# A change to a kernel

A Trainium2 kernel in Tile. Each change is traced through the code before it is run; then its result is given, and at the end why.

## The inputs

The reference program's inputs, by name, type and shape:

~~~text
x: float32 [2, 1024, 256]
cond_2048: float32 [2, 512]
cond_1024: float32 [2, 256]
mask_BxS_ik0: int32 [2, 1024]
mask_BxS_ff1: float32 [2, 1024]
L0_cond_ln_g: float32 [256]
L0_cond_ln_b: float32 [256]
L0_cond_ada_w: float32 [768, 512]
L0_cond_ada_b: float32 [768]
L0_cond_in_proj_w: float32 [1024, 256]
L0_cond_conv_w: float32 [512, 4]
L0_cond_conv_b: float32 [512]
L0_cond_x_proj_w: float32 [96, 512]
L0_cond_dt_proj_w: float32 [512, 64]
L0_cond_dt_proj_b: float32 [512]
L0_cond_A_log: float32 [512, 16]
L0_cond_D_param: float32 [512]
L0_cond_out_proj_w: float32 [256, 512]
L1_cond_norm1_g: float32 [256]
L1_cond_norm1_b: float32 [256]
L1_cond_norm2_g: float32 [256]
L1_cond_norm2_b: float32 [256]
L1_cond_Wx: float32 [512, 256]
L1_cond_bx: float32 [512]
L1_cond_Wz: float32 [512, 256]
L1_cond_bz: float32 [512]
L1_cond_Wf: float32 [256, 512]
L1_cond_bf: float32 [256]
L1_cond_Wada: float32 [768, 512]
L1_cond_bada: float32 [768]
L1_cond_Wc1: float32 [512, 512]
L1_cond_bc1: float32 [512]
L1_cond_Wc2: float32 [512, 512]
L1_cond_bc2: float32 [512]
L1_cond_Wdbc1: float32 [96, 512]
L1_cond_Wdt1: float32 [512, 64]
L1_cond_bdt1: float32 [512]
L1_cond_Alog1: float32 [512, 16]
L1_cond_Dp1: float32 [512]
L1_cond_Wdbc2: float32 [96, 512]
L1_cond_Wdt2: float32 [512, 64]
L1_cond_bdt2: float32 [512]
L1_cond_Alog2: float32 [512, 16]
L1_cond_Dp2: float32 [512]
L2_cond_norm_scale: float32 [256]
L2_cond_norm_bias: float32 [256]
L2_cond_Wq: float32 [256, 256]
L2_cond_bq: float32 [256]
L2_cond_Wk: float32 [256, 256]
L2_cond_bk: float32 [256]
L2_cond_Wv: float32 [256, 256]
L2_cond_bv: float32 [256]
L2_cond_film_emb_W: float32 [512, 512]
L2_cond_film_emb_b: float32 [512]
L2_cond_film_norm_scale: float32 [256]
L2_cond_film_norm_bias: float32 [256]
L2_cond_film_out_W: float32 [256, 256]
L2_cond_film_out_b: float32 [256]
L3_cond_norm_w: float32 [256]
L3_cond_norm_b: float32 [256]
L3_cond_q_w: float32 [256, 256]
L3_cond_q_b: float32 [256]
L3_cond_k_w: float32 [256, 256]
L3_cond_k_b: float32 [256]
L3_cond_v_w: float32 [256, 256]
L3_cond_v_b: float32 [256]
L3_cond_emb_w: float32 [512, 512]
L3_cond_emb_b: float32 [512]
L3_cond_sb_norm_w: float32 [256]
L3_cond_sb_norm_b: float32 [256]
L3_cond_out_w: float32 [256, 256]
L3_cond_out_b: float32 [256]
~~~

## The kernel

This version passes the check below. Parts that the changes do not touch are left out, as marked.

~~~python
from contextlib import ExitStack
import concourse.bass as bass
import concourse.tile as tile
from concourse import mybir
from concourse._compat import with_exitstack
from concourse.bass import ts
from concourse.bass_utils import run_bass_kernel_spmd
from concourse.masks import make_identity
F32 = mybir.dt.float32
I32 = mybir.dt.int32
AF = mybir.ActivationFunctionType
ALU = mybir.AluOpType
AX = mybir.AxisListType
B, T, D, DI, N, R = 2, 1024, 256, 512, 16, 64
H, DH = 16, 16
P = 128
NT = T // P
NS, DS = 4, 32
NK = N // NS
EPS = 1e-5
NEG = -1e30
_COLS = {}
_NCOLS = 0
for _name, _n in (
    ("ln_g0", 2), ("ln_b0", 2), ("ada_b0", 4), ("conv_w", 16), ("conv_b", 4),
    ("dt_b0", 4), ("D0", 4), ("Alog0", 64),
    ("n2g", 2), ("n2b", 2), ("bx", 4), ("bz", 4), ("bc1", 4), ("bc2", 4),
    ("dt_b1", 4), ("dt_b2", 4), ("D1", 4), ("D2", 4), ("Alog1", 64), ("Alog2", 64),
    ("ng2", 2), ("nb2", 2), ("bk2", 2), ("emb_b2", 4), ("fg2", 2), ("fb2", 2),
    ("ng3", 2), ("nb3", 2), ("bq3", 4), ("bk3", 4), ("emb_b3", 4), ("fg3", 2), ("fb3", 2),
    ("mask3", 16),
):
    _COLS[_name] = (_NCOLS, _n)
    _NCOLS += _n
_ROWS = {n: i for i, n in enumerate(("bf1", "bq2", "bv2", "bo2", "bv3", "bo3"))}
@with_exitstack
def kernel_body(ctx: ExitStack, tc: tile.TileContext, a: dict, out: bass.AP):
    nc = tc.nc
# ... lines 39 to 54 stand in the diff
        return hbp.tile([P, T], F32, tag="hb", name="hb_t")
    def dbuf(shape, name):
        return dram.tile(list(shape), F32, tag=name, name=name)
    cols = const.tile([P, _NCOLS], F32, tag="cols", name="cols")
    nc.sync.dma_start(cols, a["cols"])
    cT = const.tile([P, 4, B], F32, tag="cT", name="cT")
    nc.sync.dma_start(cT, a["condT"])
    mcol_i = const.tile([P, B * NT], I32, tag="mcol_i", name="mcol_i")
    nc.sync.dma_start(mcol_i, a["mask_i_cols"])
    ident = const.tile([P, P], F32, tag="ident", name="ident")
    make_identity(nc, ident)
    ones = const.tile([1, P], F32, tag="ones", name="ones")
    nc.gpsimd.memset(ones, 1.0)
    eps = const.tile([P, 1], F32, tag="eps", name="eps")
    nc.gpsimd.memset(eps, EPS)
    one = const.tile([P, 1], F32, tag="one", name="one")
    nc.gpsimd.memset(one, 1.0)
# ... lines 72 to 85 left out
    fold = const.tile([P, DS], F32, tag="fold", name="fold")
    for j in range(NS):
        nc.gpsimd.tensor_copy(
            fold[j * DS : (j + 1) * DS, :], ident[j * DS : (j + 1) * DS, j * DS : (j + 1) * DS]
        )
    keep = const.tile([P, B * NT], F32, tag="keep", name="keep")
    nc.vector.tensor_scalar(keep, mcol_i, 1.0, None, ALU.not_equal)
    def col(name, i=0, n=1):
        at, size = _COLS[name]
        assert i + n <= size
        return cols[:, at + i : at + i + n]
    def row(name):
        t = small.tile([1, D], F32, tag="row", name="row", bufs=1)
        nc.sync.dma_start(t, a["rows"][:, ts(_ROWS[name], D)])
        return t
    negA = []
    for i in range(3):
        t = const.tile([P, 64], F32, tag=f"negA{i}", name=f"negA{i}")
        nc.scalar.activation(t, col(f"Alog{i}", 0, 64), AF.Exp)
        nc.vector.tensor_scalar_mul(t, t, -1.0)
        negA.append(t)
    sc = const.tile([P, 4, B], F32, tag="sc", name="sc")
    nc.scalar.activation(sc, cT, AF.Silu)
    def small_t(shape, tag, bufs=2):
        return small.tile(list(shape), F32, tag=tag, name=tag, bufs=bufs)
    def load_k(name, width):
        tiles = []
        for k in range(4):
            t = abuf((P, width))
            nc.sync.dma_start(t, a[name][ts(k, P), :])
            tiles.append(t)
        return tiles
    def cond_cols(w, bias, n):
        o = const.tile([P, n, B], F32, tag=f"cc_{bias}", name=f"cc_{bias}")
        ps = bank()
        for c in range(n):
            for k in range(4):
                nc.tensor.matmul(
                    ps[:, c * B : (c + 1) * B], w[k][:, ts(c, P)], sc[:, k, :],
                    start=(k == 0), stop=(k == 3),
                )
        nc.vector.tensor_tensor(
            o, ps[:, : n * B].rearrange("p (c b) -> p c b", b=B),
            col(bias, 0, n).unsqueeze(2).to_broadcast([P, n, B]), ALU.add,
        )
        return o
    def cond_rows(w, scb, brow, at, b, name):
        o = const.tile([P, D], F32, tag=name, name=name)
        ps = bank()
        for k in range(4):
            nc.tensor.matmul(
                ps[:, :D], scb[:, k, b, :], w[k][:, at : at + D], start=(k == 0), stop=False
            )
        nc.tensor.matmul(ps[:, :D], ones, brow[:, at : at + D], start=False, stop=True)
        nc.scalar.copy(o, ps[:, :D])
        return o
    def affine(mod, scale_at, shift_at, g, bias, name):
        s = const.tile([P, 2, B], F32, tag=f"{name}s", name=f"{name}s")
        o = const.tile([P, 2, B], F32, tag=f"{name}o", name=f"{name}o")
        for c in range(2):
            nc.vector.tensor_scalar(
                s[:, c, :], mod[:, scale_at + c, :], 1.0, None, ALU.add
            )
            nc.vector.scalar_tensor_tensor(
                o[:, c, :], s[:, c, :], col(bias, c), mod[:, shift_at + c, :], ALU.mult, ALU.add
            )
            nc.vector.tensor_scalar(s[:, c, :], s[:, c, :], col(g, c), None, ALU.mult)
        return s, o
    def spread_cond():
        scb = abuf((P, 4, B, P))
        nc.vector.tensor_copy(scb, sc.unsqueeze(3).to_broadcast([P, 4, B, P]))
        return scb
    cond = {"gate1": [], "s1": [], "o1": []}
    def cond_first():
        w = load_k("ada_w0", 3 * D)
        cond["aff0"] = affine(cond_cols(w, "ada_b0", 4), 2, 0, "ln_g0", "ln_b0", "aff0")
        scb = spread_cond()
        brow = abuf((1, 3 * D))
        nc.sync.dma_start(brow, a["ada_row0"])
        cond["gate0"] = [cond_rows(w, scb, brow, 2 * D, b, f"gate0_{b}") for b in range(B)]
    def cond_later():
        scb = spread_cond()
        brow = abuf((1, 3 * D))
        nc.sync.dma_start(brow, a["ada_row1"])
        w = load_k("ada_w1", 3 * D)
        g1 = abuf((P, 2, D))
        nc.sync.dma_start(g1[:, 0, :], a["norm1_g"].partition_broadcast(P))
        nc.sync.dma_start(g1[:, 1, :], a["norm1_b"].partition_broadcast(P))
        yield
        for b in range(B):
            o = cond_rows(w, scb, brow, 0, b, f"shift1_{b}")
            yield
            s = cond_rows(w, scb, brow, D, b, f"scale1_{b}")
            yield
            cond["gate1"].append(cond_rows(w, scb, brow, 2 * D, b, f"gate1_{b}"))
            t = small_t((P, D), "t")
            nc.gpsimd.tensor_scalar(s, s, 1.0, None, ALU.add)
            nc.gpsimd.tensor_tensor(t, s, g1[:, 1, :], ALU.mult)
            nc.gpsimd.tensor_tensor(o, o, t, ALU.add)
            nc.gpsimd.tensor_tensor(s, s, g1[:, 0, :], ALU.mult)
            cond["s1"].append(s)
            cond["o1"].append(o)
            yield
        for i in (2, 3):
            w = load_k(f"emb_w{i}", 2 * D)
            cond[f"aff{i}"] = affine(
                cond_cols(w, f"emb_b{i}", 4), 0, 2, f"fg{i}", f"fb{i}", f"aff{i}"
            )
            yield
    def weight(name, k, width):
        t = wp.tile([P, k, width], F32, tag=f"w{k * width}", name=f"w_{name}")
        nc.sync.dma_start(t, a[name].rearrange("(k p) m -> p k m", p=P))
        return t
    def weight64(name):
        t = wp.tile([R, DI], F32, tag="dt", name=f"w_{name}")
        nc.sync.dma_start(t, a[name])
# ... lines 202 to 222 stand in the diff
                o[:, j, :], src[:, j, :], AF.Identity,
# ... lines 224 to 237 stand in the diff
        for k in range(n):
            nc.tensor.matmul(
                ps, w[:, k, wat + m * P : wat + (m + 1) * P], src[k][:, ts(ch, 512)],
# ... lines 241 to 246 stand in the diff
        for i in range(2):
            for k in range(n):
                nc.tensor.matmul(
                    ps[:, i, :], src[k][:, ts(2 * t2 + i, P)], w[:, k, :],
                    start=(k == 0), stop=(bias is None and k == n - 1),
                )
            if bias is not None:
                nc.tensor.matmul(ps[:, i, :], ones, bias, start=False, stop=True)
        return ps
    def twice(v, n=2):
        return v.unsqueeze(1).to_broadcast([P, n, D])
    def heads4(w, src):
        pair = [wide() for _ in range(2)]
        for j in range(4):
            r = slice(32 * j, 32 * j + 32)
            nc.tensor.matmul(
                pair[j // 2][:, ts(j % 2, 512)], w(r), src(r), start=True, stop=True
            )
        return pair
    def diag(v, name):
        t = small_t((P, P), name)
        nc.gpsimd.tensor_scalar(t, ident, v, None, ALU.mult)
# ... lines 269 to 327 stand in the diff
                    nc.tensor.matmul(
# ... lines 329 to 418 stand in the diff
        def add(self, *steps):
            self.queue.extend(steps)
        def step(self):
            while self.queue:
                try:
                    next(self.queue[0])
                    return
# ... lines 426 to 513 stand in the diff
            nc.vector.tensor_tensor(xs, xs, ps, ALU.add)
            if last:
                nc.sync.dma_start(
                    out[b, ts(t2, 2 * P), :].rearrange("(t p) d -> p t d", p=P), xs
# ... lines 518 to 527 stand in the diff
        mneg_i = abuf((P, T), I32)
        nc.sync.dma_start(mneg_i, a["mask_i"][b].partition_broadcast(P))
        mneg = abuf()
        nc.vector.tensor_scalar(mneg, mneg_i, 1.0, NEG, ALU.is_equal, ALU.mult)
        kp = [abuf((P, 4, D)) for _ in range(2)]
        for c in range(2):
            kT = abuf()
            for ch in range(2):
                nc.vector.scalar_tensor_tensor(
                    kT[:, ts(ch, 512)], project(w2, D, xn, c, ch), col("bk2", c),
                    mneg[:, ts(ch, 512)], ALU.add, ALU.add,
                )
            mx = small.tile([P, 1], F32, tag="kmx", name="kmx")
            nc.vector.tensor_reduce(mx, kT, AX.X, ALU.max, negate=True)
            sm = small.tile([P, 1], F32, tag="ksm", name="ksm")
            nc.scalar.activation(kT, kT, AF.Exp, bias=mx, accum_out=sm)
            nc.vector.reciprocal(sm, sm)
            nc.vector.tensor_scalar(kT, kT, sm, None, ALU.mult)
            for i in range(2):
                ps = bank()
                for j in range(4):
                    nc.tensor.transpose(ps[:, ts(j, P)], kT[:, ts(4 * i + j, P)], ident)
                nc.scalar.copy(
                    kp[i][:, :, ts(c, P)], ps.rearrange("p (t d) -> p t d", t=4)
                )
        r_bv2 = row("bv2")
        vp = [abuf((P, 4, D)) for _ in range(2)]
        for t2 in range(NT // 2):
            ps = by_position(w2[:, :, 2 * D : 3 * D], xn, t2, r_bv2)
            for i in range(2):
                t = 2 * t2 + i
                nc.vector.tensor_scalar(
                    vp[t // 4][:, t % 4, :], ps[:, i, :],
                    keep[:, b * NT + t : b * NT + t + 1], None, ALU.mult,
                )
        r_bq2 = row("bq2")
        qT = [abuf() for _ in range(2)]
        rq = small.tile([P, NT, H], F32, tag="rq", name="rq")
        for t2 in range(NT // 2):
            ps = by_position(w2[:, :, 0:D], xn, t2, r_bq2)
# ... lines 568 to 570 left out
            q = small.tile([P, 2, D], F32, tag="t2", name="t2")
            qv = q.rearrange("p t (h e) -> p (t h) e", e=DH)
            nc.vector.tensor_tensor(
                qv, pv, mx.unsqueeze(2).to_broadcast([P, 2 * H, DH]), ALU.subtract
            )
            nc.scalar.activation(q, q, AF.Exp)
            rv = rq[:, ts(t2, 2), :].rearrange("p t h -> p (t h)")
            nc.vector.tensor_reduce(rv, qv, AX.X, ALU.add)
            nc.vector.reciprocal(rv, rv)
            ps = bank()
            for c in range(2):
                for i in range(2):
                    nc.tensor.transpose(ps[:, ts(2 * c + i, P)], q[:, i, ts(c, P)], ident)
            for c in range(2):
                nc.scalar.copy(qT[c][:, ts(t2, 256)], ps[:, ts(c, 256)])
        at = small.tile([P, 2, P], F32, tag="at", name="at")
        for c in range(2):
            ps = bank()
            for t in range(NT):
                nc.tensor.matmul(
                    ps[:, :P], vp[t // 4][:, t % 4, ts(c, P)], kp[t // 4][:, t % 4, ts(c, P)],
                    start=(t == 0), stop=(t == NT - 1),
                )
            nc.vector.tensor_tensor(at[:, c, :], ps[:, :P], blk, ALU.mult)
        y = [abuf((P, 4, D)) for _ in range(2)]
        for t2 in range(NT // 2):
            ps = bank()
            for i in range(2):
                for c in range(2):
                    nc.tensor.matmul(
                        ps[:, ts(2 * i + c, P)], qT[c][:, ts(2 * t2 + i, P)], at[:, c, :],
# ... lines 602 to 611 left out
    def layer3(b, xb, w_qk, w_vo):
        xn = normed_channels(xb, "ng3", "nb3")
# ... lines 614 to 618 left out
        for t2 in range(NT // 2):
# ... lines 620 to 630 left out
        for g in range(4):
            qa, ka = abuf(), abuf()
            for ch in range(2):
                nc.scalar.activation(
                    qa[:, ts(ch, 512)], project(w_qk, 0, xn, g, ch), AF.Identity,
                    bias=col("bq3", g),
                )
                ps = bank()
                for k in range(2):
                    nc.tensor.matmul(
                        ps, w_qk[:, k, 512 + g * P : 512 + (g + 1) * P], xn[k][:, ts(ch, 512)],
# ... lines 642 to 644 left out
                nc.scalar.activation(
                    ka[:, ts(ch, 512)], ps, AF.Identity, bias=col("bk3", g)
                )
            mx = abuf((P, NT, P))
            nc.gpsimd.memset(mx, 0.0)
            mh = small.tile([P, NT, 2, 4], F32, tag="mh", name="mh")
            for t in range(NT):
# ... lines 652 to 662 left out
            for ch in range(2):
                ps = bank()
                for t in range(4):
                    nc.tensor.transpose(ps[:, ts(t, P)], mx[:, 4 * ch + t, :], ident)
# ... lines 667 to 669 left out
            def scores(step):
                ch, t = divmod(step, NT)
                return heads4(lambda r: ka[r, ts(t, P)], lambda r: qa[r, ts(ch, 512)])
            yg = abuf()
            ahead = scores(0)
            for step in range(2 * NT):
                ch, t = divmod(step, NT)
                if t == 0:
                    av = bank()
                es = [hb() for _ in range(2)]
                for e, ps in zip(es, ahead):
                    nc.scalar.activation(e, ps, AF.Exp)
                if step + 1 < 2 * NT:
                    ahead = scores(step + 1)
                for j in range(4):
                    nc.tensor.matmul(
                        av[32 * j : 32 * j + 32, :],
                        va[t // 2][:, t % 2, 4 * g + j, :], es[j // 2][:, ts(j % 2, 512)],
                        start=(t == 0), stop=(t == NT - 1),
                    )
                if t == NT - 1:
                    nc.vector.tensor_copy(yg[:, ts(ch, 512)], av)
            ya.append(yg)
        y = [abuf((P, 4, D)) for _ in range(2)]
        for t in range(NT):
            ps = bank()
            for g in range(4):
                nc.tensor.transpose(ps[:, ts(g, P)], ya[g][:, ts(t, P)], ident)
            pv = ps.rearrange("p (h e) -> p h e", e=32)
            rs = small.tile([P, H, 1], F32, tag="rs", name="rs")
            nc.vector.reciprocal(rs, pv[:, :, DH : DH + 1])
            nc.vector.tensor_tensor(
                y[t // 4][:, t % 4, :].rearrange("p (h e) -> p h e", e=DH),
# ... lines 703 to 749 stand in the diff
        xb.append([abuf((P, 4, D)) for _ in range(2)])
        for i in range(2):
            nc.sync.dma_start(xb[b][i], positions(x2[b], i))
        layer2(b, xb[b], w2)
    w_qk = weight("qk_w3", 2, 2 * DI)
    w_vo = weight("vo_w3", 2, 2 * D)
    for b in range(B):
        layer3(b, xb[b], w_qk, w_vo)
def _layout(i):
    import numpy as np
    f = {k: np.asarray(v) for k, v in i.items()}
    def cols(v):
        return v.reshape(-1, P).T
    def cols2(v):
        return v.reshape(-1, P, v.shape[1]).transpose(1, 0, 2).reshape(P, -1)
    def states(v):
        o = v.reshape(DI // DS, DS, NK, NS).transpose(3, 1, 0, 2)
        return o.reshape(P, -1)
    def heads(v, const_at=None):
        o = np.zeros((*v.shape[:-1], H, 32), v.dtype)
        o[..., :DH] = v.reshape(*v.shape[:-1], H, DH)
        if const_at is not None:
            o[..., const_at] = 1.0
        return o.reshape(*v.shape[:-1], H * 32)
    by_name = {
        "ln_g0": cols(f["L0_cond_ln_g"]), "ln_b0": cols(f["L0_cond_ln_b"]),
        "ada_b0": cols(f["L0_cond_ada_b"][: 2 * D]),
        "conv_w": cols2(f["L0_cond_conv_w"]), "conv_b": cols(f["L0_cond_conv_b"]),
        "dt_b0": cols(f["L0_cond_dt_proj_b"]), "D0": cols(f["L0_cond_D_param"]),
        "Alog0": states(f["L0_cond_A_log"]),
        "n2g": cols(f["L1_cond_norm2_g"]), "n2b": cols(f["L1_cond_norm2_b"]),
        "bx": cols(f["L1_cond_bx"]), "bz": cols(f["L1_cond_bz"]),
        "bc1": cols(f["L1_cond_bc1"]), "bc2": cols(f["L1_cond_bc2"]),
        "dt_b1": cols(f["L1_cond_bdt1"]), "dt_b2": cols(f["L1_cond_bdt2"]),
        "D1": cols(f["L1_cond_Dp1"]), "D2": cols(f["L1_cond_Dp2"]),
# ... lines 785 to 794 left out
    rows = {
        "bf1": f["L1_cond_bf"], "bq2": f["L2_cond_bq"], "bv2": f["L2_cond_bv"],
        "bo2": f["L2_cond_film_out_b"], "bv3": f["L3_cond_v_b"], "bo3": f["L3_cond_out_b"],
    }
    arrays = {
        "x": f["x"],
        "condT": f["cond_2048"].T.reshape(4, P, B).transpose(1, 0, 2),
# ... lines 802 to 806 left out
        "ada_w0": f["L0_cond_ada_w"].T, "ada_row0": f["L0_cond_ada_b"][None, :],
        "ada_w1": f["L1_cond_Wada"].T, "ada_row1": f["L1_cond_bada"][None, :],
        "norm1_g": f["L1_cond_norm1_g"], "norm1_b": f["L1_cond_norm1_b"],
        "emb_w2": f["L2_cond_film_emb_W"], "emb_w3": f["L3_cond_emb_w"],
        "in_w": f["L0_cond_in_proj_w"].T, "xp_w0": f["L0_cond_x_proj_w"].T,
        "dt_w0": f["L0_cond_dt_proj_w"].T, "out_w0": f["L0_cond_out_proj_w"].T,
        "xz_w": np.concatenate([f["L1_cond_Wx"].T, f["L1_cond_Wz"].T], axis=1),
        "c1_w": f["L1_cond_Wc1"].T, "c2_w": f["L1_cond_Wc2"].T,
        "xp_w1": f["L1_cond_Wdbc1"].T, "dt_w1": f["L1_cond_Wdt1"].T,
        "xp_w2": f["L1_cond_Wdbc2"].T, "dt_w2": f["L1_cond_Wdt2"].T,
        "f_w": f["L1_cond_Wf"].T,
# ... lines 818 to 837 left out
~~~

## The check

Each version is built for the chip and then run in the instruction-level simulator with its race detector on. The run must end, and the outputs must be finite and agree with the reference within bounds. A version can fail by a data race, a semaphore race, a deadlock, NaN or inf, wrong values, a read of memory that it has not written, or a refusal by the build. The simulator fills memory that was never written with NaN and refuses most reads of bytes that still belong to an earlier tile. Tile gives a tile its slot at its first write; tiles of one tag take their slots in the order in which the code first writes them, while other ready work may be reordered; a deadlock over slots is found when the kernel is built. The race detector takes semaphore waits and drains, with what follows from them, as order. Queue order serves between TensorE's matmuls and transposes, except in the row-tile case below; on another engine it does not order a compute instruction's write after an earlier compute instruction's read, whatever the distance. It also counts as data races, when nothing orders them, two engines on one PSUM bank and 32-partition quadrant, reads included; two matmuls from different row tiles of one tiling mode into one bank and quadrant; and two Pool instructions in which different Q7 cores both read or both write the same 16 partitions, the cores being counted from each operand's start partition. A wait on an engine's compute instruction covers its earlier compute instructions. Most reads of SBUF or PSUM bytes last written under another tensor's name are refused, padding included.

## Change 1, to the kernel above

~~~diff
--- before.py
+++ after.py
@@ -39,16 +39,17 @@
     const = ctx.enter_context(tc.tile_pool(name="const", bufs=1))
     wp = ctx.enter_context(tc.tile_pool(name="wp", bufs=1))
     act = ctx.enter_context(tc.tile_pool(name="act", bufs=13))
-    hbp = ctx.enter_context(tc.tile_pool(name="hbp", bufs=4))
+    hbp = ctx.enter_context(tc.tile_pool(name="hbp", bufs=5))
     small = ctx.enter_context(tc.tile_pool(name="small", bufs=2))
     dram = ctx.enter_context(tc.tile_pool(name="dram", bufs=1, space=bass.MemoryType.DRAM))
-    psA = ctx.enter_context(tc.tile_pool(name="psA", bufs=3, space=bass.MemoryType.PSUM))
     psC = ctx.enter_context(tc.tile_pool(name="psC", bufs=2, space=bass.MemoryType.PSUM))
     home = [act]
     def abuf(shape=(P, T), dtype=F32):
         return home[0].tile(list(shape), dtype, tag="act", name="act_t")
-    def wide():
-        return psA.tile([P, T], F32, tag="wide", name="wide_t")
+    wides = []
+    def wide(tag="wide"):
+        bufs = {"dA": 2, "ys": 1, "wide": 3}[tag]
+        return wides[-1].tile([P, T], F32, tag=tag, name=f"{tag}_t", bufs=bufs)
     def bank():
         return psC.tile([P, 512], F32, tag="bank", name="bank_t")
     def hb():
@@ -202,21 +203,36 @@
         return t
     def positions(src, i):
         return src[ts(i, 512), :].rearrange("(t p) d -> p t d", p=P)
-    def normed(src):
+    def pipe(*pairs):
+        last = None
+        for make, use in pairs:
+            if last is not None:
+                last[0](last[1])
+            last = (use, make())
+            yield
+        last[0](last[1])
+        yield
+    def stats(src):
         mv = small_t((P, 4, 2), "mv", 4)
         for j in range(4):
             st = small_t((P, 6), "st", 4)
             nc.vector.bn_stats(st, src[:, j, :])
             nc.vector.bn_aggr(mv[:, j, :], st)
+        return mv
+    def root(mv):
         r = small_t((P, 4), "rstd", 4)
-        q = small_t((P, 4), "newt", 4)
         nc.scalar.activation(r, mv[:, :, 1], AF.Ln, bias=eps)
         nc.scalar.activation(r, r, AF.Exp, scale=-0.5)
+        return r
+    def refine(mv, r):
+        q = small_t((P, 4), "newt", 4)
         nc.vector.scalar_tensor_tensor(q, mv[:, :, 1], EPS, r, ALU.add, ALU.mult)
         nc.vector.tensor_tensor(q, q, r, ALU.mult)
         nc.vector.tensor_scalar(q, q, -0.5, 1.5, ALU.mult, ALU.add)
         nc.vector.tensor_tensor(r, r, q, ALU.mult)
         nc.vector.scalar_tensor_tensor(q, mv[:, :, 0], -1.0, r, ALU.mult, ALU.mult)
+        return q
+    def scaled(src, r, q):
         o = abuf((P, 4, D))
         for j in range(4):
             nc.scalar.activation(
@@ -224,14 +240,32 @@
                 bias=q[:, j : j + 1], scale=r[:, j : j + 1],
             )
         return o
-    def channels(src, i, dst, func, scale, bias):
-        for c in range(2):
+    def normed(src, res):
+        mvs = []
+        for t in src:
+            mvs.append(stats(t))
+            yield
+        rs = [root(mv) for mv in mvs]
+        yield
+        qs = [refine(mv, r) for mv, r in zip(mvs, rs)]
+        yield
+        for t, r, q in zip(src, rs, qs):
+            res.append(scaled(t, r, q))
+            yield
+    def channels(src, dst, func, scale, bias):
+        def turn(i, c):
             ps = bank()
             for j in range(4):
-                nc.tensor.transpose(ps[:, ts(j, P)], src[:, j, ts(c, P)], ident)
+                nc.tensor.transpose(ps[:, ts(j, P)], src[i][:, j, ts(c, P)], ident)
+            return ps
+        def take(i, c, ps):
             nc.scalar.activation(
                 dst[c][:, ts(i, 512)], ps, func, bias=bias(c), scale=scale(c)
             )
+        return pipe(*(
+            (lambda i=i, c=c: turn(i, c), lambda ps, i=i, c=c: take(i, c, ps))
+            for i in range(2) for c in range(2)
+        ))
     def project(w, wat, src, m, ch):
         ps = bank()
         n = len(src)
@@ -241,6 +275,22 @@
                 start=(k == 0), stop=(k == n - 1),
             )
         return ps
+    def projected(w, wat, src, func, bias, res, keep=True, to=None):
+        def take(m, ch, ps):
+            if ch == 0:
+                res.append(abuf())
+            kw = {} if bias is None else {"bias": bias(m)}
+            nc.scalar.activation(res[-1][:, ts(ch, 512)], ps, func, **kw)
+            if ch == 1:
+                if to is not None:
+                    nc.sync.dma_start(to[ts(m, P), :], res[-1])
+                if not keep:
+                    res.pop()
+        return pipe(*(
+            (lambda m=m, ch=ch: project(w, wat, src, m, ch),
+             lambda ps, m=m, ch=ch: take(m, ch, ps))
+            for m in range(4) for ch in range(2)
+        ))
     def by_position(w, src, t2, bias=None):
         ps = bank().rearrange("p (t d) -> p t d", t=2)
         n = len(src)
@@ -269,59 +319,73 @@
         return t
     def ssm_inputs(key, u, w_xp, w_dt, dt_b, st):
         dbl = abuf((R + 2 * N, T))
-        for ch in range(2):
+        def low(ch):
             ps = bank()
             for k in range(4):
                 nc.tensor.matmul(
                     ps[: R + 2 * N, :], w_xp[:, k, :], u[k][:, ts(ch, 512)],
                     start=(k == 0), stop=(k == 3),
                 )
+            return ps
+        def take(ch, ps):
             nc.scalar.copy(dbl[:, ts(ch, 512)], ps[: R + 2 * N, :])
-            yield
+        yield from pipe(*(
+            (lambda ch=ch: low(ch), lambda ps, ch=ch: take(ch, ps)) for ch in range(2)
+        ))
         st["bc"] = dbuf((2 * N, T), f"bc_{key}")
         nc.sync.dma_start(st["bc"], dbl[R : R + 2 * N, :])
         st["dt"] = dbuf((2, DI, T), f"dt_{key}")
-        for d in range(4):
-            dt, dtu = abuf(), abuf()
-            for ch in range(2):
-                ps = bank()
-                nc.tensor.matmul(
-                    ps, w_dt[:, ts(d, P)], dbl[:R, ts(ch, 512)], start=True, stop=True
-                )
-                nc.scalar.activation(dt[:, ts(ch, 512)], ps, AF.Abs, bias=col(dt_b, d))
-                nc.scalar.activation(dtu[:, ts(ch, 512)], ps, AF.Relu, bias=col(dt_b, d))
-            nc.scalar.activation(dt, dt, AF.Exp, scale=-1.0)
-            nc.scalar.activation(dt, dt, AF.Ln, bias=one)
-            yield
-            nc.gpsimd.tensor_tensor(dt, dt, dtu, ALU.add)
-            nc.sync.dma_start(st["dt"][0, ts(d, P), :], dt)
-            nc.gpsimd.tensor_tensor(dtu, dt, u[d], ALU.mult)
-            nc.sync.dma_start(st["dt"][1, ts(d, P), :], dtu)
-            yield
+        made = []
+        def high(d, ch):
+            ps = bank()
+            nc.tensor.matmul(
+                ps, w_dt[:, ts(d, P)], dbl[:R, ts(ch, 512)], start=True, stop=True
+            )
+            return ps
+        def parts(d, ch, ps):
+            if ch == 0:
+                made.append((abuf(), abuf()))
+            dt, dtu = made[-1]
+            nc.scalar.activation(dt[:, ts(ch, 512)], ps, AF.Abs, bias=col(dt_b, d))
+            nc.scalar.activation(dtu[:, ts(ch, 512)], ps, AF.Relu, bias=col(dt_b, d))
+            if ch == 1:
+                nc.scalar.activation(dt, dt, AF.Exp, scale=-1.0)
+                nc.scalar.activation(dt, dt, AF.Ln, bias=one)
+                nc.gpsimd.tensor_tensor(dt, dt, dtu, ALU.add)
+                nc.sync.dma_start(st["dt"][0, ts(d, P), :], dt)
+                nc.gpsimd.tensor_tensor(dtu, dt, u[d], ALU.mult)
+                nc.sync.dma_start(st["dt"][1, ts(d, P), :], dtu)
+        yield from pipe(*(
+            (lambda d=d, ch=ch: high(d, ch), lambda ps, d=d, ch=ch: parts(d, ch, ps))
+            for d in range(4) for ch in range(2)
+        ))
     def layer0(b, st):
+        xt = [abuf((P, 4, D)) for _ in range(2)]
+        for i in range(2):
+            nc.sync.dma_start(xt[i], positions(a["x"][b], i))
         w_in = weight("in_w", 2, 2 * DI)
+        yield
+        o = []
+        yield from normed(xt, o)
+        xn = [abuf() for _ in range(2)]
         s0, o0 = cond["aff0"]
-        xn = [abuf() for _ in range(2)]
-        for i in range(2):
-            xt = abuf((P, 4, D))
-            nc.sync.dma_start(xt, positions(a["x"][b], i))
-            o = normed(xt)
-            yield
-            channels(
-                o, i, xn, AF.Identity,
-                lambda c: s0[:, c, b : b + 1], lambda c: o0[:, c, b : b + 1],
-            )
-            yield
+        yield from channels(
+            o, xn, AF.Identity, lambda c: s0[:, c, b : b + 1], lambda c: o0[:, c, b : b + 1]
+        )
+        w_xp, w_dt = weight("xp_w0", 4, R + 2 * N), weight64("dt_w0")
         u = []
         st["u"] = dbuf((DI, T), f"u0{b}")
+        st["g"] = dbuf((DI, T), f"g0{b}")
         for m in range(4):
             dg = [diag(col("conv_w", 4 * m + j), f"dg{j}") for j in range(4)]
-            xin = abuf((P, T))
-            for ch in range(2):
-                nc.scalar.copy(xin[:, ts(ch, 512)], project(w_in, 0, xn, m, ch))
-            yield
-            t = abuf()
-            for ch in range(2):
+            xin = abuf()
+            def take(ch, ps):
+                nc.scalar.copy(xin[:, ts(ch, 512)], ps)
+            yield from pipe(*(
+                (lambda ch=ch: project(w_in, 0, xn, m, ch), lambda ps, ch=ch: take(ch, ps))
+                for ch in range(2)
+            ))
+            def conv(ch):
                 ps = bank()
                 for j in range(4):
                     lag = j if ch == 0 else 0
@@ -329,90 +393,78 @@
                         ps[:, lag:], dg[3 - j], xin[:, 512 * ch + lag - j : 512 * ch + 512 - j],
                         start=(j == 0), stop=(j == 3),
                     )
-                nc.scalar.activation(
-                    t[:, ts(ch, 512)], ps, AF.Silu, bias=col("conv_b", m)
-                )
+                return ps
+            t = abuf()
+            def silu(ch, ps):
+                nc.scalar.activation(t[:, ts(ch, 512)], ps, AF.Silu, bias=col("conv_b", m))
+            yield from pipe(*(
+                (lambda ch=ch: conv(ch), lambda ps, ch=ch: silu(ch, ps)) for ch in range(2)
+            ))
             nc.sync.dma_start(st["u"][ts(m, P), :], t)
             u.append(t)
-            yield
-        st["g"] = dbuf((DI, T), f"g0{b}")
-        for m in range(4):
-            t = abuf()
-            for ch in range(2):
-                nc.scalar.activation(
-                    t[:, ts(ch, 512)], project(w_in, DI, xn, m, ch), AF.Silu
-                )
-            nc.sync.dma_start(st["g"][ts(m, P), :], t)
-            yield
-        yield from ssm_inputs(
-            f"0{b}", u, weight("xp_w0", 4, R + 2 * N), weight64("dt_w0"), "dt_b0", st
-        )
+        yield from projected(w_in, DI, xn, AF.Silu, None, [], False, st["g"])
+        yield from ssm_inputs(f"0{b}", u, w_xp, w_dt, "dt_b0", st)
     def layer1(b, x0, st1, st2):
-        w_xz = weight("xz_w", 2, 2 * DI)
-        st1["x"] = st2["x"] = dbuf((T, D), f"x1{b}")
-        xn = [abuf() for _ in range(2)]
-        for i in range(2):
-            xt = abuf((P, 4, D))
-            nc.sync.dma_start(xt, positions(x0, i))
-            skip = normed(xt)
-            yield
-            nc.vector.tensor_tensor(skip, skip, twice(cond["s1"][b], 4), ALU.mult)
-            nc.gpsimd.tensor_tensor(skip, skip, twice(cond["o1"][b], 4), ALU.add)
-            yield
-            o = normed(skip)
-            nc.gpsimd.tensor_tensor(skip, skip, twice(cond["gate1"][b], 4), ALU.mult)
-            nc.gpsimd.tensor_tensor(xt, xt, skip, ALU.add)
-            nc.sync.dma_start(positions(st1["x"], i), xt)
-            yield
-            channels(o, i, xn, AF.Identity, lambda c: col("n2g", c), lambda c: col("n2b", c))
-            yield
-        st2["g"] = dbuf((DI, T), f"g1{b}")
-        for m in range(4):
-            t = abuf()
-            for ch in range(2):
-                nc.scalar.activation(
-                    t[:, ts(ch, 512)], project(w_xz, 0, xn, m, ch), AF.Silu, bias=col("bx", m)
-                )
-            nc.sync.dma_start(st2["g"][ts(m, P), :], t)
-            yield
         mz = []
-        for m in range(4):
-            t = abuf()
-            for ch in range(2):
-                nc.scalar.activation(
-                    t[:, ts(ch, 512)], project(w_xz, DI, xn, m, ch), AF.Identity,
-                    bias=col("bz", m),
-                )
-            mz.append(t)
-            yield
-        for i, st in ((1, st1), (2, st2)):
+        xn = []
+        def one_way(i, st):
             wz = weight(f"c{i}_w", 4, DI)
+            w_xp, w_dt = weight(f"xp_w{i}", 4, R + 2 * N), weight64(f"dt_w{i}")
             st["u"] = dbuf((DI, T), f"u{i}{b}")
             z = []
-            for m in range(4):
-                t = abuf()
-                for ch in range(2):
-                    nc.scalar.activation(
-                        t[:, ts(ch, 512)], project(wz, 0, mz, m, ch), AF.Identity,
-                        bias=col(f"bc{i}", m),
-                    )
-                nc.sync.dma_start(st["u"][ts(m, P), :], t)
-                z.append(t)
+            yield from projected(
+                wz, 0, mz, AF.Identity, lambda m: col(f"bc{i}", m), z, True, st["u"]
+            )
+            yield from ssm_inputs(f"{i}{b}", z, w_xp, w_dt, f"dt_b{i}", st)
+        def first():
+            xt = [abuf((P, 4, D)) for _ in range(2)]
+            for i in range(2):
+                nc.sync.dma_start(xt[i], positions(x0, i))
+            w_xz = weight("xz_w", 2, 2 * DI)
+            st1["x"] = dbuf((T, D), f"x1{b}")
+            yield
+            skip = []
+            yield from normed(xt, skip)
+            for v in skip:
+                nc.vector.tensor_tensor(v, v, twice(cond["s1"][b], 4), ALU.mult)
+                nc.gpsimd.tensor_tensor(v, v, twice(cond["o1"][b], 4), ALU.add)
                 yield
-            yield from ssm_inputs(
-                f"{i}{b}", z, weight(f"xp_w{i}", 4, R + 2 * N), weight64(f"dt_w{i}"),
-                f"dt_b{i}", st,
-            )
+            o = []
+            yield from normed(skip, o)
+            for i, v in enumerate(skip):
+                nc.gpsimd.tensor_tensor(v, v, twice(cond["gate1"][b], 4), ALU.mult)
+                nc.gpsimd.tensor_tensor(xt[i], xt[i], v, ALU.add)
+                nc.sync.dma_start(positions(st1["x"], i), xt[i])
+                yield
+            xn.extend(abuf() for _ in range(2))
+            yield from channels(
+                o, xn, AF.Identity, lambda c: col("n2g", c), lambda c: col("n2b", c)
+            )
+            yield from projected(
+                w_xz, DI, xn, AF.Identity, lambda m: col("bz", m), mz
+            )
+            st2["g"] = dbuf((DI, T), f"g1{b}")
+            yield from projected(
+                w_xz, 0, xn, AF.Silu, lambda m: col("bx", m), [], False, st2["g"]
+            )
+            yield from one_way(1, st1)
+        return first(), one_way(2, st2)
     def residual(y, w, bias, gate, src, dst):
-        for t2 in range(NT // 2):
+        def part(v, t2):
+            return v[ts(t2, 2 * P), :].rearrange("(t p) d -> p t d", p=P)
+        def make(t2):
             xr = small_t((P, 2, D), "xr")
-            nc.sync.dma_start(xr, src[ts(t2, 2 * P), :].rearrange("(t p) d -> p t d", p=P))
-            ps = by_position(w, y, t2, bias)
+            nc.sync.dma_start(xr, part(src, t2))
+            return xr, by_position(w, y, t2, bias)
+        def use(t2, v):
+            xr, ps = v
             t = small_t((P, 2, D), "t2")
             nc.vector.tensor_tensor(t, ps, twice(gate), ALU.mult)
             nc.gpsimd.tensor_tensor(xr, xr, t, ALU.add)
-            nc.sync.dma_start(dst[ts(t2, 2 * P), :].rearrange("(t p) d -> p t d", p=P), xr)
-            yield
+            nc.sync.dma_start(part(dst, t2), xr)
+        return pipe(*(
+            (lambda t2=t2: make(t2), lambda v, t2=t2: use(t2, v)) for t2 in range(NT // 2)
+        ))
     class Behind:
         def __init__(self):
             self.queue = []
@@ -426,88 +478,156 @@
                 except StopIteration:
                     self.queue.pop(0)
         def finish(self, steps):
-            while steps in self.queue:
+            while any(steps is q for q in self.queue):
                 self.step()
     behind = Behind()
-    def scan(pools, st, nA, Dp, rev, gate, add=None):
-        bcp, spread, fin, yp = pools
-        bcs = [[], []]
-        for k in range(NK):
+    class Scan:
+        def __init__(self, key, nA, Dp, rev, gate, add=None):
+            self.st = {"key": key}
+            self.nA, self.Dp, self.rev, self.gate, self.add = nA, Dp, rev, gate, add
+            self.bc = [[None] * NK, [None] * NK]
+            self.sp, self.ys, self.rest, self.res = {}, {}, {}, []
+        def load_bc(self, k):
             for w in range(2):
                 t = bcp.tile([P, T], F32, tag="bc", name="bc")
                 at = w * N + k * NS
                 nc.sync.dma_start(
-                    t, st["bc"][at : at + NS, :].unsqueeze(1).to_broadcast([NS, DS, T])
-                )
-                bcs[w].append(t)
-        res = []
-        if not gate:
-            st["y"] = dbuf((DI, T), f"y_{st['key']}")
-        for d in range(4):
-            rest = []
-            for key, src in (("u", st["u"]), ("y", add), ("g", st["g"] if gate else None)):
-                if src is not None:
-                    t = fin.tile([P, T], F32, tag=f"f{key}", name=f"f{key}")
-                    nc.sync.dma_start(t, src[ts(d, P), :])
-                    rest.append(t)
-            dgD = diag(col(Dp, d), "dgD")
-            ys = wide()
-            for c in range(4):
-                dt_s, dtu_s = [
-                    spread.tile([P, T], F32, tag=f"sp{w}", name=f"sp{w}") for w in range(2)
-                ]
-                for w, t in enumerate((dt_s, dtu_s)):
-                    nc.sync.dma_start(
-                        t,
-                        st["dt"][w, d * P + c * DS : d * P + (c + 1) * DS, :]
-                        .unsqueeze(0).to_broadcast([NS, DS, T]),
+                    t, self.st["bc"][at : at + NS, :].unsqueeze(1).to_broadcast([NS, DS, T])
+                )
+                self.bc[w][k] = t
+        def load_spread(self, c):
+            self.sp[c] = []
+            for w in range(2):
+                t = spread.tile([P, T], F32, tag=f"sp{w}", name=f"sp{w}")
+                nc.sync.dma_start(
+                    t,
+                    self.st["dt"][w, c * DS : (c + 1) * DS, :]
+                    .unsqueeze(0).to_broadcast([NS, DS, T]),
+                )
+                self.sp[c].append(t)
+        def load_rest(self, d):
+            srcs = {"u": self.st["u"]}
+            if self.add is not None:
+                srcs["y"] = self.add.st["y"]
+            if self.gate:
+                srcs["g"] = self.st["g"]
+            self.rest[d] = {"D": diag(col(self.Dp, d), "dgD")}
+            for key, src in srcs.items():
+                t = fin.tile([P, T], F32, tag=f"f{key}", name=f"f{key}")
+                nc.sync.dma_start(t, src[ts(d, P), :])
+                self.rest[d][key] = t
+        def decay(self, c, k):
+            dA = wide("dA")
+            at = c * NK + k
+            nc.scalar.activation(dA, self.sp[c][0], AF.Exp, scale=self.nA[:, at : at + 1])
+            return dA
+        def inputs(self, c, k):
+            e = hb()
+            nc.gpsimd.tensor_tensor(e, self.sp[c][1], self.bc[0][k], ALU.mult)
+            return e
+        def tile(self, c, k, dA, e):
+            h = e if k == NK - 1 else dA
+            if self.rev:
+                nc.vector.tensor_tensor_scan(
+                    h[:, ::-1], dA[:, ::-1], e[:, ::-1], 0.0, ALU.mult, ALU.add
+                )
+            else:
+                nc.vector.tensor_tensor_scan(h, dA, e, 0.0, ALU.mult, ALU.add)
+            eng = nc.gpsimd if k == NK - 1 else nc.vector
+            eng.tensor_tensor(e, h, self.bc[1][k], ALU.mult)
+        def fold(self, c, k, e):
+            d, at = divmod(c, 4)
+            if at == 0 and k == 0:
+                self.ys[d] = wide("ys")
+                rest = self.rest[d]
+                for ch in range(2):
+                    nc.tensor.matmul(
+                        self.ys[d][:, ts(ch, 512)], rest["D"], rest["u"][:, ts(ch, 512)],
+                        start=True, stop=False,
                     )
-                for k in range(NK):
-                    dA = wide()
-                    at = (4 * d + c) * NK + k
-                    nc.scalar.activation(dA, dt_s, AF.Exp, scale=nA[:, at : at + 1])
-                    e = hb()
-                    nc.gpsimd.tensor_tensor(e, dtu_s, bcs[0][k], ALU.mult)
-                    h = e if k == NK - 1 else dA
-                    if rev:
-                        nc.vector.tensor_tensor_scan(
-                            h[:, ::-1], dA[:, ::-1], e[:, ::-1], 0.0, ALU.mult, ALU.add
+                    if self.add is not None:
+                        nc.tensor.matmul(
+                            self.ys[d][:, ts(ch, 512)], ident, rest["y"][:, ts(ch, 512)],
+                            start=False, stop=False,
                         )
-                    else:
-                        nc.vector.tensor_tensor_scan(h, dA, e, 0.0, ALU.mult, ALU.add)
-                    eng = nc.gpsimd if k == NK - 1 else nc.vector
-                    eng.tensor_tensor(e, h, bcs[1][k], ALU.mult)
-                    for ch in range(2):
-                        nc.tensor.matmul(
-                            ys[c * DS : (c + 1) * DS, ts(ch, 512)], fold,
-                            e[:, ts(ch, 512)], start=(k == 0), stop=False,
-                        )
-                    behind.step()
             for ch in range(2):
                 nc.tensor.matmul(
-                    ys[:, ts(ch, 512)], dgD, rest[0][:, ts(ch, 512)], start=False,
-                    stop=(add is None),
-                )
-                if add is not None:
-                    nc.tensor.matmul(
-                        ys[:, ts(ch, 512)], ident, rest[1][:, ts(ch, 512)], start=False, stop=True
-                    )
+                    self.ys[d][at * DS : (at + 1) * DS, ts(ch, 512)], fold,
+                    e[:, ts(ch, 512)], start=False, stop=(k == NK - 1),
+                )
+        def finish(self, d):
             t = yp.tile([P, T], F32, tag="y", name="y")
-            if gate:
-                nc.vector.tensor_tensor(t, ys, rest[-1], ALU.mult)
-                res.append(t)
+            if self.gate:
+                nc.vector.tensor_tensor(t, self.ys[d], self.rest[d]["g"], ALU.mult)
+                self.res.append(t)
             else:
-                nc.scalar.copy(t, ys)
-                nc.sync.dma_start(st["y"][ts(d, P), :], t)
-        return res
+                if d == 0:
+                    self.st["y"] = dbuf((DI, T), f"y_{self.st['key']}")
+                nc.scalar.copy(t, self.ys[d])
+                nc.sync.dma_start(self.st["y"][ts(d, P), :], t)
+    def chain(scans, ready, rates, after):
+        tiles = [(i, c, k) for i in range(len(scans)) for c in range(DI // DS) for k in range(NK)]
+        dA, e = {}, {}
+        owed = 0.0
+        loaded = set()
+        def load(i, c):
+            if i < len(scans) and c <= last_c and (i, c) not in loaded:
+                loaded.add((i, c))
+                scans[i].load_spread(c)
+        def ahead(n, made, kind):
+            if n < len(tiles) and n not in made:
+                i, c, k = tiles[n]
+                made[n] = getattr(scans[i], kind)(c, k)
+        last_c = DI // DS - 1
+        behind.finish(ready[0])
+        for k in range(NK):
+            scans[0].load_bc(k)
+        load(0, 0)
+        scans[0].load_rest(0)
+        for n, (i, c, k) in enumerate(tiles):
+            s = scans[i]
+            if k == 0:
+                if c == last_c - 1 and i + 1 < len(scans):
+                    behind.finish(ready[i + 1])
+                    scans[i + 1].load_rest(0)
+                elif c % 4 == 2 and c < last_c - 1:
+                    s.load_rest(c // 4 + 1)
+                if c == last_c and i + 1 < len(scans):
+                    scans[i + 1].load_bc(0)
+                    load(i + 1, 0)
+                else:
+                    load(i, c + 1)
+            for m in range(n, n + 2):
+                ahead(m, dA, "decay")
+            for m in range(n, n + 3):
+                ahead(m, e, "inputs")
+            owed += rates[i]
+            while owed >= 1.0:
+                behind.step()
+                owed -= 1.0
+            if k == 1 and c % 4 == 0:
+                if c:
+                    s.finish(c // 4 - 1)
+                elif i:
+                    scans[i - 1].finish(3)
+                    after[i - 1]()
+            s.tile(c, k, dA.pop(n), e[n])
+            s.fold(c, k, e.pop(n))
+            if c == last_c and k < NK - 1 and i + 1 < len(scans):
+                scans[i + 1].load_bc(k + 1)
+        scans[-1].finish(3)
+        after[-1]()
+    def run(steps):
+        for _ in steps:
+            pass
     def stylize(b, xb, y, aff, w_o, bias, last):
         s, o = cond[aff]
         hT = [abuf() for _ in range(2)]
-        for i in range(2):
-            channels(
-                normed(y[i]), i, hT, AF.Silu,
-                lambda c: s[:, c, b : b + 1], lambda c: o[:, c, b : b + 1],
-            )
+        yn = []
+        run(normed(y, yn))
+        run(channels(
+            yn, hT, AF.Silu, lambda c: s[:, c, b : b + 1], lambda c: o[:, c, b : b + 1]
+        ))
         for t2 in range(NT // 2):
             ps = by_position(w_o, hT, t2, bias)
             xs = xb[t2 // 2][:, ts(t2 % 2, 2), :]
@@ -518,10 +638,9 @@
                 )
     def normed_channels(xb, g, bias):
         xn = [abuf() for _ in range(2)]
-        for i in range(2):
-            channels(
-                normed(xb[i]), i, xn, AF.Identity, lambda c: col(g, c), lambda c: col(bias, c)
-            )
+        o = []
+        run(normed(xb, o))
+        run(channels(o, xn, AF.Identity, lambda c: col(g, c), lambda c: col(bias, c)))
         return xn
     def layer2(b, xb, w2):
         xn = normed_channels(xb, "ng2", "nb2")
@@ -703,47 +822,54 @@
                 pv[:, :, 0:DH], rs.to_broadcast([P, H, DH]), ALU.mult,
             )
         stylize(b, xb, y, "aff3", w_vo[:, :, D:], row("bo3"), True)
+    ordered = ctx.enter_context(tc.manual_schedule())
     x0 = [dbuf((T, D), f"x0{b}") for b in range(B)]
     x2 = [dbuf((T, D), f"x2{b}") for b in range(B)]
-    cond_first()
     with ExitStack() as s:
-        pools = [
+        bcp, spread, fin, yp = [
             s.enter_context(tc.tile_pool(name=n, bufs=k))
             for n, k in (("bcp", 10), ("spread", 2), ("fin", 1), ("yp", 4))
         ]
-        st = {k: {"key": k} for k in ("00", "01", "10", "20", "11", "21")}
-        pre = {k: layer0(int(k[1]), st[k]) for k in ("00", "01")}
-        for b in range(B):
-            pre[f"1{b}"] = layer1(b, x0[b], st[f"1{b}"], st[f"2{b}"])
-        behind.add(pre["00"])
-        behind.finish(pre["00"])
+        wides.append(s.enter_context(tc.tile_pool(name="psS", bufs=1, space=bass.MemoryType.PSUM)))
+        s00 = Scan("00", negA[0], "D0", False, True)
+        s01 = Scan("01", negA[0], "D0", False, True)
+        s10 = Scan("10", negA[1], "D1", False, False)
+        s20 = Scan("20", negA[2], "D2", True, True, s10)
+        s11 = Scan("11", negA[1], "D1", False, False)
+        s21 = Scan("21", negA[2], "D2", True, True, s11)
+        p00, p01 = layer0(0, s00.st), layer0(1, s01.st)
+        p10, p20 = layer1(0, x0[0], s10.st, s20.st)
+        p11, p21 = layer1(1, x0[1], s11.st, s21.st)
         later = cond_later()
-        behind.add(pre["01"], later)
-        y = scan(pools, st["00"], negA[0], "D0", False, True)
-        behind.finish(later)
         def out0(b, y):
             yield from residual(
                 y, weight("out_w0", 4, D), None, cond["gate0"][b], a["x"][b], x0[b]
             )
-        def out1(b, y):
+        def out1(b, x1, y):
             yield from residual(
-                y, weight("f_w", 4, D), row("bf1"), cond["gate1"][b], st[f"1{b}"]["x"], x2[b]
-            )
-        behind.add(out0(0, y), pre["10"])
-        y = scan(pools, st["01"], negA[0], "D0", False, True)
-        behind.finish(pre["10"])
-        behind.add(out0(1, y), pre["11"])
-        scan(pools, st["10"], negA[1], "D1", False, False)
-        y = scan(pools, st["20"], negA[2], "D2", True, True, st["10"]["y"])
-        behind.finish(pre["11"])
-        last = out1(0, y)
-        behind.add(last)
-        scan(pools, st["11"], negA[1], "D1", False, False)
-        behind.finish(last)
-        y = scan(pools, st["21"], negA[2], "D2", True, True, st["11"]["y"])
-        for _ in out1(1, y):
-            pass
+                y, weight("f_w", 4, D), row("bf1"), cond["gate1"][b], x1, x2[b]
+            )
+        behind.add(p00)
+        behind.step()
+        cond_first()
+        behind.add(p01, later)
+        chain(
+            [s00, s01, s10, s20, s11, s21],
+            [p00, later, p10, p20, p11, p21],
+            [1.1, 1.2, 1.2, 1.2, 1.2, 1.0],
+            [
+                lambda: behind.add(out0(0, s00.res), p10),
+                lambda: behind.add(out0(1, s01.res), p20, p11),
+                lambda: None,
+                lambda: behind.add(out1(0, s10.st["x"], s20.res), p21),
+                lambda: None,
+                lambda: behind.add(out1(1, s11.st["x"], s21.res)),
+            ],
+        )
+        while behind.queue:
+            behind.step()
     home[0] = ctx.enter_context(tc.tile_pool(name="act2", bufs=20))
+    wides.append(ctx.enter_context(tc.tile_pool(name="psA", bufs=3, space=bass.MemoryType.PSUM)))
     w2 = weight("w2", 2, 4 * D)
     xb = []
     for b in range(B):
~~~

### Trace

1. Inventory, in diff order.
 - Pools: `hbp` 4 to 5; `psA` moves to the end; `wide(tag)` gives `dA` 2, `ys` 1, `wide` 3.
 - `pipe`, and `normed` split into generators (tags `mv`, `st`, `rstd`, `newt`).
 - `channels` and `projected`: `bank` and `act` tiles.
 - `ssm_inputs`: `dbl`, `dt`, `dtu`.
 - `layer0`, `layer1`: weight tags `w2048`, `w384`, `dt`; DRAM buffers `u`, `g`, `x1`.
 - `residual`: tags `xr`, `t2`, `bank`.
 - `Scan`: tags `bc`, `sp0`, `sp1`, `fu`, `fy`, `fg`, `dA`, `ys`, `y`, `hb`; matmul flags change.
 - `chain`: a new order of loads, decays, inputs and finishes.
 - `stylize`, `normed_channels`: generators run to the end.
 - Top level: `tc.manual_schedule()`, six scans, new queue order; `psA` opens after the scans.

2. PSUM space. `psC` is 2 banks of 2 KiB. `psS` holds `dA` 2 x 2 banks and `ys` 1 x 2 banks, 6 in all, so 8 of 8. The `with ExitStack() as s` closes `psS` before `psA` asks for 3 x 2 = 6; again 8. `wides[-1]` names the open pool both times. It fits exactly.

3. Accumulation in `ys`. Previously the first fold of each 32-partition quadrant carried start. Now `rest["D"]` with `start=True, stop=False` writes all 128 partitions of each half, then the folds add with `start=False`. By the Trainium skill's PSUM page, a first matmul clears the bits of its bank over the quadrants written and sets those of its columns. Each half is 512 fp32 = one bank, so the two starts do not clear each other. For c = 0..3 the folds land on partitions 0, 32, 64 and 96, where bits are set. The sum contains D·u, optionally y, and 16 folds. Correct.

4. Does `pipe` hold too many banks? Each trip uses the former tile before `make()`, so one `bank` is live across a yield. Only the head of `behind.queue` advances, and the chain takes no `bank`. Two slots suffice.

5. Act slots, 13. `p00` has taken two `xt` when `cond_first` adds 4 weights, `scb` and `brow`: 8. In `layer1`, four `mz`, four `z`, `dbl`, `dt`, `dtu` are 11. `mz` of batch 0 stays live through `out0(1, ...)`, which takes no act tile, to `p20`. This closes too.

6. Are weights of one tag overlapped? `xz_w` and `c1_w` are both 2048 wide with one buffer. `yield from one_way(1, st1)` follows both `projected(w_xz, ...)`, so the last read of `xz_w` is written before the first write of `c1_w`. `p20` starts only after `p10`. Fine.

7. The ahead windows. At tile n, `decay` has made n and n+1: 2 `dA`, with n-1 already consumed. `inputs` has made n..n+2: 3 of 5 `hb`. `spread` has 2 buffers: c and c+1, the load of c+1 standing at k = 0 after c-1 is done. `bc`: 8 at the start; at c = 15, k = 0 two more make 10. After that tile, pair k = 0 is used up and pair 1 of the next scan takes its place. 10 of 10 is enough.

8. `fin` has one buffer: `("fin", 1)`. Its tags are `fu`, `fy` and `fg`. Does each previous tile see its last access before the next is written? `fu` of d is read only in the first fold of d, at `at == 0 and k == 0`, c = 4d. The next `load_rest` stands at `c % 4 == 2`, c = 4d + 2. `fu` and `fy` close.

9. The same question for `fg`. Scan 0 has `gate` True. `scans[0].load_rest(0)` writes fg(0) into the sole slot. Its only read is `nc.vector.tensor_tensor(t, self.ys[d], self.rest[d]["g"], ALU.mult)` in `finish(0)`. That call is `s.finish(c // 4 - 1)` under `if k == 1 and c % 4 == 0`, so c = 4, k = 1, n = 17. But `elif c % 4 == 2 and c < last_c - 1: s.load_rest(c // 4 + 1)` runs at c = 2, k = 0, n = 8, and writes fg(1). Nine tiles before fg(0) is read, its slot is asked for again.

10. Could that DMA merely be put off until `finish(0)`? `ordered = ctx.enter_context(tc.manual_schedule())` is entered before all of this; by its name it keeps instructions in written order. Even if only order within a queue is kept, the DMA of fg(1) is on `nc.sync`. Just after it, still at c = 2, k = 0, `load(i, c + 1)` issues the `sp0` and `sp1` loads of c = 3, also on `nc.sync`. `finish(0)` reads `ys[0]`, whose last four folds at c = 3 need `e` made from those very spread tiles. The ring is: fg(1) waits for the release of fg(0); fg(0) waits for `finish(0)`; `finish(0)` waits for the folds of c = 3; they wait for the spread loads queued behind fg(1). Nothing breaks it.

11. `ys` has one buffer as well. At c = 4, k = 0 (n = 16) `self.ys[d] = wide("ys")` takes ys(1) and its D matmul writes it, while ys(0) is read only by `finish(0)` at n = 17. In whole written order this is a second demand on a held slot. Under order per engine the vector multiply could still release it unless a queued step in between waits on TensorE, so this one alone would be less certain. It is reached after n = 8 anyway.

12. The `yp` slots: scan 1's first finish at c = 4 needs `s00.res` read out. About 16 x 1.2 = 19 steps lie between and `out0` takes about 5. DRAM order: `out0(0)` is queued before `p10`, `out0(1)` before `p11`; `s10.st["y"]` exists from c = 4 of scan 2, before scan 3's `load_rest(0)` at c = 14. All close.

13. Operands: for k = 3 the Pool multiply reads `h = e` in SBUF; `dA` in PSUM is touched only by ScalarE and VectorE. Legal. SBUF growth is one 4 KiB slot in `hbp`; the full total cannot be formed from the printed lines.

14. Weighing. The `fg` slot cycle stands in the first scan at its ninth tile, on straight-line code, and is independent of timing. The `ys` slot is a second place of the same kind. Numerics and bank use hold. What remains uncertain is whether the ordered mode would still let a blocked first write slip behind later DMAs of its queue; the printed name points against it. The forecast is a deadlock over slots found when the kernel is built.

Verdict before the run: it deadlocks (chance of passing: 10 in 100).

### Result

The version deadlocked.

~~~text
DeadlockException: Deadlock detected!
Tile fg_713 (needed by I-714, InstDMACopy from kernel.py::517) is waiting for a slot of tag 'fg' (without tag= or offset=, a tile's tag is its name) of pool 'fin' (bufs=1); all of that tag's slots are held by fg_559.
If the tiles on a line above must be live at the same time, raise bufs= for their tag or give some of them another tag.
  line 960, in kernel: with tile.TileContext(nc) as tc:
~~~

## Trying a fix

Step 9 found it: `fg_713`, wanted by DMA I-714, is a later `fg` from `load_rest`; `fg_559` holds `fin`'s one slot until `finish`. Loading `fg` after `finish` needs no added SBUF. Step 11's `ys` demand is mended by finishing at k = 0.

~~~diff
--- before.py
+++ after.py
@@ -510,6 +510,4 @@
             if self.add is not None:
                 srcs["y"] = self.add.st["y"]
-            if self.gate:
-                srcs["g"] = self.st["g"]
             self.rest[d] = {"D": diag(col(self.Dp, d), "dgD")}
             for key, src in srcs.items():
@@ -517,4 +515,9 @@
                 nc.sync.dma_start(t, src[ts(d, P), :])
                 self.rest[d][key] = t
+        def load_gate(self, d):
+            if self.gate:
+                t = fin.tile([P, T], F32, tag="fg", name="fg")
+                nc.sync.dma_start(t, self.st["g"][ts(d, P), :])
+                self.rest[d]["g"] = t
         def decay(self, c, k):
             dA = wide("dA")
@@ -606,5 +609,5 @@
                 behind.step()
                 owed -= 1.0
-            if k == 1 and c % 4 == 0:
+            if k == 0 and c % 4 == 0:
                 if c:
                     s.finish(c // 4 - 1)
@@ -612,4 +615,5 @@
                     scans[i - 1].finish(3)
                     after[i - 1]()
+                s.load_gate(c // 4)
             s.tile(c, k, dA.pop(n), e[n])
             s.fold(c, k, e.pop(n))
~~~

Every `fg` load now follows the `finish` that reads its predecessor, between scans too, and each `ys` is finished before the next fold takes its slot. No pool grows. Each gate still loads before its own `finish`, four c-steps later. The remaining risk is a fault that the deadlock hid: a slot cycle among queued steps under `tc.manual_schedule()`. Passing is more likely than not. Chance of passing: 77 in 100.

The patched version passed the check.

The pass confirms that loading each gate after the preceding `finish` cures the fault for the check; the patched version was not run on a chip. It gives up asking for the gate two c-steps earlier. The new place of the gate load was not run without the move of `finish` to k = 0, so the need for that move is not proven; the code suggests more order than needed there. A second `fg` slot, which the message offers, would have to fit the SBUF total, which the printed lines do not give.

## Why change 1 failed

A slot is freed by its tile's last access, so the next tile in that slot cannot be written while that access depends on work queued behind the write. The rule follows from the message and the code. Before the change, the `rest` loads opened each trip over d and the multiply by `rest[-1]` closed it, so each read was written before the next load.

On a chip. The build stops while the instructions are being ordered, so no program exists and nothing reaches a chip.

The trace in hindsight. Steps 8 to 10 decided it, and their counts n = 8 and n = 17 hold. Step 10 leaned partly on the name `manual_schedule`, a guess; its ring needed only order on `nc.sync`.

Step 14 goes too far where it calls the `ys` slot a second place of the same kind. The read of ys(0) in `finish(0)` is on VectorE and needs the folds of c = 3, which are written before ys(1) asks for the slot. In the first scan one step of `behind` runs at n = 17, and its use takes a bank made a step earlier. So nothing there closes a ring if only order per engine is kept. The patched version finishes first, so its pass does not test that place.

The pass supports the space, bank and accumulation closings of steps 2 to 7.

To carry over. When first writes are moved ahead in a hand-ordered pipeline, compare for each tag with one slot, as here, the place of a tile's first write with that of the last access of the tile before it. If the write comes first, check whether that last access, directly or through other engines, needs the write or anything queued behind it on the same engine.
